# A change to a kernel

A Trainium2 kernel in raw Bass. Each change is traced through the code before it is run; then its result is given, and at the end why.

## The inputs

The reference program's inputs, by name, type and shape:

~~~text
x: float32 [8, 256, 128]
ctx_1024: float32 [8, 256, 128]
mask_Bx1xSxS2_ik1: int32 [8, 1, 256, 256]
L0_attn_w_qkv: float32 [384, 128]
L0_attn_w_out: float32 [128, 128]
L0_attn_fc_code: float32 [1, 16, 2, 8]
L0_xattn_igate_kernel: float32 [384, 4]
L0_xattn_igate_bias: float32 [4]
L0_xattn_fgate_kernel: float32 [384, 4]
L0_xattn_fgate_bias: float32 [4]
L0_xattn_rms_scale: float32 [32]
L0_ffn_W_fc: float32 [512, 128]
L0_ffn_ln_w: float32 [512]
L0_ffn_ln_b: float32 [512]
L0_ffn_W_proj: float32 [128, 512]
L1_attn_norm_w: float32 [128]
L1_attn_norm_b: float32 [128]
L1_attn_in_w: float32 [256, 128]
L1_attn_in_b: float32 [256]
L1_attn_conv_w: float32 [128, 1, 3]
L1_attn_conv_b: float32 [128]
L1_attn_dt_w: float32 [64, 128]
L1_attn_dt_b: float32 [64]
L1_attn_b_w: float32 [64, 128]
L1_attn_b_b: float32 [64]
L1_attn_c_w: float32 [64, 128]
L1_attn_c_b: float32 [64]
L1_attn_a_log: float32 [64]
L1_attn_d: float32 [128]
L1_attn_out_w: float32 [128, 192]
L1_attn_out_b: float32 [128]
L1_xattn_Wk: float32 [128, 128]
L1_xattn_bk: float32 [128]
L1_xattn_Wq: float32 [128, 128]
L1_xattn_bq: float32 [128]
L1_xattn_Wv: float32 [128, 128]
L1_xattn_bv: float32 [128]
L1_xattn_W1: float32 [128, 512]
L1_xattn_b1: float32 [512]
L1_xattn_W2: float32 [512, 128]
L1_xattn_b2: float32 [128]
L1_ffn_W_in: float32 [21840, 128]
L1_ffn_b_in: float32 [21840]
L1_ffn_W_out: float32 [128, 21840]
L2_attn_Wq: float32 [128, 128]
L2_attn_Wk: float32 [128, 128]
L2_attn_Wv: float32 [128, 128]
L2_attn_Wo: float32 [128, 128]
L2_xattn_Wv: float32 [8, 8]
L2_xattn_Wk: float32 [8, 8]
L2_xattn_Wq: float32 [8, 8]
L2_xattn_Wo: float32 [128, 128]
L2_xattn_bo: float32 [128]
L2_ffn_router_w: float32 [128, 8]
L2_ffn_router_b: float32 [8]
L2_ffn_sw1: float32 [128, 256]
L2_ffn_sb1: float32 [256]
L2_ffn_sw2: float32 [256, 128]
L2_ffn_sb2: float32 [128]
L2_ffn_rw1: float32 [8, 128, 256]
L2_ffn_rb1: float32 [8, 256]
L2_ffn_rw2: float32 [8, 256, 128]
L2_ffn_rb2: float32 [8, 128]
L3_attn_W_dq: float32 [32, 128]
L3_attn_W_uq: float32 [128, 32]
L3_attn_W_dkv: float32 [32, 128]
L3_attn_W_uk: float32 [128, 32]
L3_attn_W_uv: float32 [128, 32]
L3_attn_W_o: float32 [128, 128]
L3_xattn_Wq1: float32 [128, 128]
L3_xattn_Wk1: float32 [128, 128]
L3_xattn_Wv1: float32 [128, 128]
L3_xattn_Wq2: float32 [128, 128]
L3_xattn_Wk2: float32 [128, 128]
L3_xattn_Wv2: float32 [128, 128]
L3_xattn_fc1_w: float32 [128, 128]
L3_xattn_fc1_b: float32 [128]
L3_xattn_fc2_w: float32 [128, 128]
L3_xattn_fc2_b: float32 [128]
L3_xattn_ln1_g: float32 [128]
L3_xattn_ln1_b: float32 [128]
L3_xattn_ln2_g: float32 [128]
L3_xattn_ln2_b: float32 [128]
L3_xattn_ln3_g: float32 [128]
L3_xattn_ln3_b: float32 [128]
L3_ffn_w_ln1: float32 [128]
L3_ffn_Wq: float32 [128, 1024]
L3_ffn_Wkva: float32 [128, 48]
L3_ffn_Wkvb: float32 [16, 512]
L3_ffn_Wo: float32 [1024, 128]
L3_ffn_w_ln2: float32 [128]
L3_ffn_Wgate: float32 [128, 8]
L3_ffn_expert_bias: float32 [8]
L3_ffn_Wg: float32 [8, 128, 64]
L3_ffn_Wu: float32 [8, 128, 64]
L3_ffn_Wd: float32 [8, 64, 128]
L3_ffn_sWg: float32 [1, 128, 64]
L3_ffn_sWu: float32 [1, 128, 64]
L3_ffn_sWd: float32 [1, 64, 128]
~~~

## The kernel

This version passes the check below. Parts that the changes do not touch are left out, as marked.

~~~python
from contextlib import ExitStack
import numpy as np
import concourse.bass as bass
from concourse import mybir
F32 = mybir.dt.float32
BF16 = mybir.dt.bfloat16
I32 = mybir.dt.int32
U32 = mybir.dt.uint32
ALU = mybir.AluOpType
ACT = mybir.ActivationFunctionType
AX = mybir.AxisListType
P = 128
B = 8
T = 256
D = 128
NT = B * T // P
TILES = 4
COLS = TILES * P
TURNS = NT // TILES
SEQS = TILES * P // T
HALVES = T // P
LN_EPS = 1e-5
class Chain:
    def __init__(self, eng, sem, turn=0, per_turn=0):
        self.eng, self.sem, self.base, self.per_turn, self.n = eng, sem, turn * per_turn, per_turn, 0
    def __call__(self, step):
        self.n += 1
        step.then_inc(self.sem, 1)
        self.eng.wait_ge(self.sem, self.base + self.n)
    def end(self):
        assert self.n == self.per_turn, f"{self.sem} counts {self.n} steps in a turn"
def tiles_of(x, turn, j=None):
# ... lines 33 to 38 stand in the diff
def aggregate(v, g, tiles):
    for n in tiles:
        last = v.bn_aggr(g.next_moments[:, n, :], g.x_stats[:, n, :])
    return last
def invert_deviations(pool, g):
    pool.wait_ge(g.aggregated, 1)
    pool.tensor_tensor(g.next_rstd[:, :], g.next_moments[:, :, 1], g.eps.broadcast_to([P, NT]), ALU.add).then_inc(g.variance_shifted, 1)
    pool.wait_ge(g.variance_shifted, 1)
    pool.tensor_tensor(g.next_rstd[:, :], g.next_rstd[:, :], g.minus_half[:, :], ALU.pow).then_inc(g.rstd_made, 1)
    pool.wait_ge(g.rstd_made, 1)
def normalise(v, g, t, dst):
    for j in range(TILES):
        n = bass.ds(t * TILES + j, 1)
        last = v.tensor_scalar(dst[:, j, :], tiles_of(g.x, t, j), g.moments[:, n, 0:1].rearrange("p n o -> p (n o)"),
                               g.rstd[:, n], ALU.subtract, ALU.mult)
    return last
def take_stats(v, g, t):
    for j in range(TILES):
        last = v.bn_stats(g.x_stats[:, bass.ds(t * TILES + j, 1), :].rearrange("p n s -> p (n s)"), tiles_of(g.x, t, j))
    return last
def layer0_attention(nc, g, w):
    HEAD, CODES = 8, 2
    SCALE = HEAD ** -0.5
    with ExitStack() as ctx:
        sb = lambda n, s, d=F32: ctx.enter_context(nc.sbuf_tensor("a0_" + n, s, d))
        ps = lambda n, s, d=F32: ctx.enter_context(nc.psum_tensor("a0_" + n, s, d))
        sem = lambda n: g.semaphore(nc, ctx, "a0_" + n)
        code_mix = sb("code_mix", [P, CODES, P])
        w_code = sb("w_code", [P, 2 * CODES, P])
        xn = sb("xn", [P, TILES, D])
        xnT = sb("xnT", [P, COLS])
        key_max = sb("key_max", [P, CODES * SEQS])
        q0 = sb("q0", [P, COLS])
        q_max = sb("q_max", [P, COLS])
        q_exp = sb("q_exp", [P, CODES, COLS])
        q_sum = sb("q_sum", [P, COLS])
        denominator = sb("denominator", [P, COLS])
        key_exp = sb("key_exp", [P, CODES, COLS])
        kv = sb("kv", [P, CODES, COLS])
        key_cum = sb("key_cum", [P, CODES, COLS])
        kv_cum = sb("kv_cum", [P, CODES, COLS])
        mixT = sb("mixT", [P, COLS])
        ps_t = ps("ps_t", [P, COLS])
        ps_q = ps("ps_q", [P, CODES, COLS])
        ps_k = ps("ps_k", [P, CODES, COLS])
        ps_v = ps("ps_v", [P, COLS])
        ps_o = ps("ps_o", [P, TILES, D])
# ... lines 86 to 94 left out
        BOUNDS = g.seq_starts[:, 0:CODES * COLS]
# ... lines 96 to 111 left out
        def _(v):
# ... lines 113 to 130 left out
            def finish(t):
                of = slice(t * TILES, (t + 1) * TILES)
                v.wait_ge(out_made, t + 1)
                v.tensor_tensor(g.x[:, of, :], g.x[:, of, :], ps_o[:, :, :], ALU.add).then_inc(added, 1)
# ... lines 135 to 139 left out
            def turn(t):
# ... lines 141 to 152 left out
                v.tensor_tensor(kv[:, :, :], key_exp[:, :, :],
                                ps_v[:, :].rearrange("p (o t) -> p o t", o=1).broadcast_to([P, CODES, COLS]), ALU.mult)\
# ... lines 155 to 181 left out
        def _(pe):
            pe.wait_ge(mixed, 1)
            for i, nat in enumerate((w["wq"], w["wk"])):
                for c in range(CODES):
                    last = pe.matmul(ps_o[:, 2 * i + c, :], nat, code_mix[:, c, :], start=True, stop=True)
            last.then_inc(w_made, 1)
            pe.wait_ge(w_ready, 1)
            def turn_tokens(t):
                pe.wait_ge(xn_ready, t + 1)
                for j in range(TILES):
                    last = pe.transpose(ps_t[:, j * P:(j + 1) * P], xn[:, j, :], g.ident)
# ... lines 193 to 204 left out
            def project_out(t):
                pe.wait_ge(mix_ready, t + 1)
                pe.wait_ge(added, t)
                for j in range(TILES):
                    last = pe.matmul(ps_o[:, j, :], mixT[:, j * P:(j + 1) * P], w["woT"], start=True, stop=True)
# ... lines 210 to 217 left out
        @block.scalar
        def _(a):
            a.wait_ge(w_made, 1)
            a.activation(w_code[:, :, :], ps_o[:, :, :], ACT.Copy).then_inc(w_ready, 1)
            def copy_tokens(t):
                a.wait_ge(xT_made, t + 1)
                a.activation(xnT[:, :], ps_t[:, :], ACT.Copy).then_inc(xnT_ready, 1)
            def turn(t, is_last):
                a.wait_ge(qkv_made, t + 1)
                a.activation(q0[:, :], ps_q[:, 0, :], ACT.Copy).then_inc(q0_ready, 1)
                a.wait_ge(max_ready, t + 1)
                for c in range(CODES):
                    for s in range(SEQS):
                        i = c * SEQS + s
                        last = a.activation(key_exp[:, c, s * T:(s + 1) * T], ps_k[:, c, s * T:(s + 1) * T], ACT.Exp,
                                            bias=key_max[:, i:i + 1])
                last.then_inc(key_ready, 1)
                a.wait_ge(qsub_ready, t + 1)
                a.activation(q_exp[:, :, :], q_exp[:, :, :], ACT.Exp).then_inc(qexp_ready, 1)
                if not is_last:
                    copy_tokens(t + 1)
            copy_tokens(0)
            for t in range(TURNS):
                turn(t, t == TURNS - 1)
def layer0_mlstm(nc, g, w):
    NH, HD = 4, 32
    V1 = HD + 1
    WIDE = T + P
    ALL = NT * P
    UNITS = B
    ROWS = UNITS * NH
    PIECES = 3
    I_AT = 32
    APART = 2 * ROWS + NH
    with ExitStack() as ctx:
        sb = lambda n, s, d=F32: ctx.enter_context(nc.sbuf_tensor("x0_" + n, s, d))
        ps = lambda n, s, d=F32: ctx.enter_context(nc.psum_tensor("x0_" + n, s, d))
        sem = lambda n: g.semaphore(nc, ctx, "x0_" + n)
        v_ones = sb("v_ones", [P, NT, NH, V1])
        xn, xnT = sb("xn", [P, 2, TILES, D]), sb("xnT", [P, ALL])
        gates_x, gates_c = (sb(n, [P, UNITS * APART]) for n in ("gates_x", "gates_c"))
        f_gate, f_log, f_sum = (sb(n, [ROWS, T]) for n in ("f_gate", "f_log", "f_sum"))
        g_rows, m_rows, least = (sb(n, [ROWS, T]) for n in ("g_rows", "m_rows", "least"))
        ones, zeros = sb("ones", [ROWS, T]), sb("zeros", [ROWS, T])
        m_rest, m_mid = sb("m_rest", [ROWS, T]), sb("m_mid", [ROWS, T], BF16)
        m_pieces, minus_pick = sb("m_pieces", [PIECES * ROWS, T], BF16), sb("minus_pick", [PIECES * ROWS, ROWS], BF16)
        all_cols = sb("all_cols", [P, NT, 2, NH])
        decay = sb("decay", [P, 2, NH, WIDE])
        weight = sb("weight", [P, 2, NH, WIDE])
        norm = sb("norm", [P, HALVES, NH])
        heads = sb("heads", [P, NT, NH, HD])
        squares = sb("squares", [P, 2, HALVES, NH, HD])
        power = sb("power", [P, NT, NH])
        rms_row, warm = sb("rms_row", [P, HD]), sb("warm", [P, 1])
        ps_t = ps("ps_t", [P, COLS])
        ps_m = ps("ps_m", [P, NH, T])
        ps_kq = ps("ps_kq", [P, NH, 512])
        ps_o = ps("ps_o", [P, 512])
        ps_g = ps_kq[:, 0, 0:T]
        ps_turn = (ps_t[:, :], ps_kq[:, 1, :])
        out_places = tuple(a[:, 0:HALVES * NH * V1].rearrange("p (j h d) -> p j h d", j=HALVES, h=NH) for a in (ps_o, ps_t))
        cols_ps = ps_t[:, 0:2 * HALVES * ROWS].rearrange("p (k j r) -> p k j r", k=2, j=HALVES)
        steps, v_ready = sem("steps"), sem("v_ready")
        xn_ready, xT_made, xnT_ready, gates_made = sem("xn_ready"), sem("xT_made"), sem("xnT_ready"), sem("gates_made")
        gates_ready, weights_ready, gate_steps = sem("gates_ready"), sem("weights_ready"), sem("gate_steps")
        flog_ready, sum_ready, least_ready = sem("flog_ready"), sem("sum_ready"), sem("least_ready")
        pieces_made, pieces_ready, g_ready = sem("pieces_made"), sem("pieces_ready"), sem("g_ready")
        cols_made, cols_ready = sem("cols_made"), sem("cols_ready")
        max_made, masked, decay_ready = sem("max_made"), sem("masked"), sem("decay_ready")
        kq_made, weighted, out_made, scaled = sem("kq_made"), sem("weighted"), sem("out_made"), sem("scaled")
# ... lines 288 to 296 left out
        def _(pool):
# ... lines 298 to 304 left out
            for n in range(UNITS):
                flat = heads[:, n * HALVES:(n + 1) * HALVES, :, :].rearrange("p j h d -> p (j h) d")
                pool.wait_ge(scaled, n + 1)
# ... lines 308 to 318 left out
        def _(v):
# ... lines 320 to 340 left out
            v.memset(v_ones[:, :, :, HD:V1], 1.0)
# ... lines 342 to 377 left out
            def make_heads(n):
                out_of = out_places[n % 2]
                v.wait_ge(out_made, n + 1)
                if n >= 1:
                    v.wait_ge(scaled, n)
# ... lines 383 to 388 left out
                last.then_inc(scaled, 1)
# ... lines 390 to 436 left out
        def _(pe):
# ... lines 438 to 464 left out
                for half in range(HALVES):
                    last = pe.matmul(cols_ps[:, k, half, :], rows[:, half * P:(half + 1) * P], g.ident[0:ROWS, 0:ROWS],
                                     start=True, stop=True)
                return last
            def scores(n):
                for pair in range(NH // 2):
                    if n >= 1:
                        pe.wait_ge(weighted, 2 * (n - 1) + pair + 1)
                    for half, part, at, queries in ((0, slice(0, T), 0, T), (1, slice(T, WIDE), P, P)):
                        for h in (2 * pair, 2 * pair + 1):
                            rows = slice(HD * h, HD * (h + 1))
                            last = pe.matmul(ps_kq[:, h, part], g.ctxT[rows, n * T + half * P:n * T + (half + 1) * P],
                                             xnT[rows, n * T + at:n * T + at + queries], start=True, stop=True)
                    last.then_inc(kq_made, 1)
            def spread_maxima(n):
                if n >= 1:
                    pe.wait_ge(masked, n)
                for h in range(NH):
                    last = pe.matmul(ps_m[:, h, :], minus_pick[:, n * NH + h:n * NH + h + 1].broadcast_to([PIECES * ROWS, P]), m_pieces[:, :], start=True, stop=True)
                last.then_inc(max_made, 1)
            def outputs(n):
                pe.wait_ge(weighted, 2 * n + 2)
                if n == 0:
                    pe.wait_ge(v_ready, 1)
                    pe.wait_ge(cols_ready, 1)
                if n >= 2:
                    pe.wait_ge(scaled, n - 1)
                out_of = out_places[n % 2]
                for h in range(NH):
                    value = lambda half: v_ones[:, n * HALVES + half, h, :]
                    pe.matmul(out_of[:, 0, h, :], weight[:, n % 2, h, 0:P], value(0), start=True, stop=True)
# ... lines 496 to 514 stand in the diff
        @block.scalar
        def _(a):
            a.wait_ge(g.loaded["L0_xattn"], 16)
            for k in range(PIECES):
                rows = slice(k * ROWS, (k + 1) * ROWS)
                last = a.activation(minus_pick[rows, :], g.ident[rows, rows], ACT.Copy, scale=-1.0)
            last.then_inc(picks_ready, 1)
            for t in range(TURNS):
                a.wait_ge(xT_made, t + 1)
                a.activation(xnT[:, t * COLS:(t + 1) * COLS], ps_turn[t % 2], ACT.Copy).then_inc(xnT_ready, 1)
            a.activation(warm[:, :], w["rms_eps"], ACT.Exp)
            a.wait_ge(gates_made, 1)
            a.activation(f_gate[:, :], ps_g[0:ROWS, :], ACT.Identity, bias=w["fbias"])
            a.activation(g_rows[:, :], ps_g[I_AT:I_AT + ROWS, :], ACT.Identity, bias=w["ibias"]).then_inc(gates_ready, 1)
            step = Chain(a, act_steps)
            a.wait_ge(gates_ready, 1)
            step(a.activation(f_log[:, :], f_gate[:, :], ACT.Abs))
            step(a.activation(f_log[:, :], f_log[:, :], ACT.Exp, scale=-1.0))
            a.activation(f_log[:, :], f_log[:, :], ACT.Ln, bias=1.0).then_inc(flog_ready, 1)
            a.wait_ge(sum_ready, 1)
            a.activation(least[:, :], least[:, :], ACT.Exp, scale=-1.0).then_inc(least_ready, 1)
            a.wait_ge(pieces_made, 1)
            a.activation(m_pieces[ROWS:2 * ROWS, :], m_mid[:, :], ACT.Copy)
            a.wait_ge(pieces_made, 2)
            a.activation(m_pieces[2 * ROWS:3 * ROWS, :], m_rest[:, :], ACT.Copy).then_inc(pieces_ready, 1)
            a.wait_ge(cols_ready, 1)
            for n in range(UNITS):
                a.wait_ge(masked, n + 1)
                for h in range(NH):
                    for half, part in enumerate((slice(0, T), slice(T, WIDE))):
                        last = a.activation(decay[:, n % 2, h, part], decay[:, n % 2, h, part], ACT.Exp,
                                            bias=all_cols[:, n * HALVES + half, 0, h:h + 1])
                last.then_inc(decay_ready, 1)
def layer0_ternary_ffn(nc, g, w):
# ... lines 549 to 551 left out
    with ExitStack() as ctx:
        sb = lambda n, s, d=F32: ctx.enter_context(nc.sbuf_tensor("f0_" + n, s, d))
        ps = lambda n, s, d=F32: ctx.enter_context(nc.psum_tensor("f0_" + n, s, d))
# ... lines 555 to 557 left out
        xn, xnT = sb("xn", [P, 2, TILES, D]), sb("xnT", [P, 2, COLS])
# ... lines 559 to 561 left out
        hT = sb("hT", [P, 2, CHUNKS, COLS])
        ps_t = ps("ps_t", [P, COLS])
        ps_h = ps("ps_h", [P, TILES, HID])
        ps_hT = ps("ps_hT", [P, 2, COLS])
        ps_o = ps("ps_o", [P, TILES, D])
# ... lines 567 to 589 left out
        def _(v):
# ... lines 591 to 600 left out
            def copy_tokens(t):
# ... lines 602 to 604 left out
                v.tensor_copy(xnT[:, t % 2, :], ps_t[:, :]).then_inc(xnT_ready, 1)
# ... lines 606 to 615 left out
            step(v.tensor_scalar(gamma[:, :], ps_o[:, 0, 0:2], 1.0 / (P * HID), 1e-6, ALU.mult, ALU.add))
# ... lines 617 to 634 left out
            def add(t):
                v.wait_ge(out_made, t + 1)
                v.tensor_tensor(tiles_of(g.x, t), tiles_of(g.x, t), ps_o[:, :, :], ALU.add).then_inc(added, 1)
# ... lines 638 to 659 left out
        def _(pe):
            pe.wait_ge(g.loaded["L0_ffn"], 16)
            pe.wait_ge(prep, 1)
            pe.matmul(ps_o[:, 0, 0:2], g.ones, total[:, :], start=True, stop=True).then_inc(totals_made, 1)
            def turn_tokens(t):
                pe.wait_ge(xn_ready, t + 1)
                pe.wait_ge(xnT_ready, t)
                for j in range(TILES):
                    last = pe.transpose(ps_t[:, j * P:(j + 1) * P], xn[:, t % 2, j, :], g.ident)
# ... lines 669 to 684 left out
            def project_out(t):
                pe.wait_ge(added, t)
                pe.wait_ge(hT_ready, (t + 1) * CHUNKS)
                for j in range(TILES):
                    for c in range(CHUNKS):
                        last = pe.matmul(ps_o[:, j, :], hT[:, t % 2, c, j * P:(j + 1) * P], ternary[:, 1, c * P:(c + 1) * P],
# ... lines 691 to 708 left out
        def _(a):
            a.wait_ge(xT_made, 1)
            a.activation(xnT[:, 0, :], ps_t[:, :], ACT.Copy).then_inc(xnT_ready, 1)
# ... lines 712 to 729 left out
def layer1_state_space(nc, g, w):
    S = 64
    PAD = T + 2
    BIAS_K, BIAS_AT = 96, 32
    with ExitStack() as ctx:
        sb = lambda n, s, d=F32: ctx.enter_context(nc.sbuf_tensor("a1_" + n, s, d))
        ps = lambda n, s, d=F32: ctx.enter_context(nc.psum_tensor("a1_" + n, s, d))
# ... lines 737 to 740 left out
        xn, xnT = sb("xn", [P, TILES, D]), sb("xnT", [P, COLS])
        proj, conv = sb("proj", [P, SEQS, PAD]), sb("conv", [P, 2, SEQS, T])
        bias_rows, ones_rows, b_rest = sb("bias_rows", [BIAS_K, D], BF16), sb("ones_rows", [BIAS_K, P], BF16), sb("b_rest", [1, 2, D])
        zT = sb("zT", [P, COLS])
        pre, absolute, soft, decay, gate_b, gate_c = (
            sb(n, [S, COLS]) for n in ("pre", "absolute", "soft", "decay", "gate_b", "gate_c"))
        states = sb("states", [S, 2, COLS])
        ps_t, ps_x, ps_z, ps_dtc, ps_b = (ps(n, [P, COLS]) for n in ("ps_t", "ps_x", "ps_z", "ps_dtc", "ps_b"))
        ps_o = ps("ps_o", [P, TILES, D])
# ... lines 750 to 776 left out
        def _(v):
# ... lines 778 to 809 left out
            def add(t):
                v.wait_ge(out_made, t + 1)
                v.wait_ge(summed, t + 1)
                v.tensor_tensor(tiles_of(g.x, t), tiles_of(g.x, t), ps_o[:, :, :], ALU.add).then_inc(added, 1)
# ... lines 814 to 850 left out
        def _(pe):
            pe.wait_ge(g.loaded["L1_attn"], 16)
            def turn_tokens(t):
                pe.wait_ge(xn_ready, t + 1)
                for j in range(TILES):
                    last = pe.transpose(ps_t[:, j * P:(j + 1) * P], xn[:, j, :], g.ident)
# ... lines 857 to 866 left out
            def project_out(t, tiles):
# ... lines 868 to 873 left out
                for j in tiles:
                    s, c = divmod(j * P, T)
                    pe.matmul(ps_o[:, j, :], conv[:, t % 2, s, c:c + P], out_d[:, :], start=True, stop=False)
                    pe.matmul(ps_o[:, j, :], states[:, t % 2, j * P:(j + 1) * P], w["out_yT"], start=False, stop=False)
                    last = pe.matmul(ps_o[:, j, :], ones_rows[:, :], bias_rows[:, :], start=False, stop=True)
# ... lines 879 to 894 left out
        def _(a):
            a.wait_ge(g.loaded["L1_attn"], 16)
            a.activation(rate[:, 0:1], w["a_log"], ACT.Exp).then_inc(rate_exp, 1)
            def shift_tokens(t):
                a.wait_ge(xT_made, t + 1)
                a.activation(xnT[:, :], ps_t[:, :], ACT.Identity, scale=w["norm_w"], bias=w["norm_b"]).then_inc(xnT_ready, 1)
# ... lines 901 to 933 left out
def attention16(nc, g, w, name, tag, scale, from_x, causal, values_from_x=False, tail=None):
    NH, HD = 16, 8
# ... lines 936 to 940 left out
    V1 = 32
# ... lines 942 to 952 left out
    with ExitStack() as ctx:
        sb = lambda n, s, d=F32: ctx.enter_context(nc.sbuf_tensor(tag + n, s, d))
        ps = lambda n, s, d=F32: ctx.enter_context(nc.psum_tensor(tag + n, s, d))
# ... lines 956 to 961 left out
        v_ones = sb("v_ones", [P, KEPT, HALVES, NH, V1])
# ... lines 963 to 967 left out
        hT = sb("hT", [P, 2, 4, COLS]) if tail == "mlp" else None
# ... lines 969 to 975 left out
        ps_o, ps_p = ps("ps_o", [P, 512]), ps("ps_p", [P, 512])
# ... lines 977 to 1002 left out
        for slot in slots:
# ... lines 1004 to 1089 left out
        def _(v):
# ... lines 1091 to 1123 left out
            def divide(n):
                u, group = divmod(n, GROUPS)
                of = ps_o[:, 0:T].rearrange("p (j i d) -> p j i d", j=HALVES, i=SIDE)
# ... lines 1127 to 1174 left out
            if tail == "mlp":
                for t in range(TURNS):
                    of = slice(t * TILES, (t + 1) * TILES)
                    v.wait_ge(mlp_made, t + 1)
                    v.tensor_tensor(g.x[:, of, :], g.x[:, of, :], (ps_p, ps_o)[t % 2][:, :].rearrange("p (j d) -> p j d", j=TILES),
# ... lines 1180 to 1193 left out
        def _(pe):
# ... lines 1195 to 1201 left out
            def take_sum_bank(kind, of):
# ... lines 1203 to 1206 left out
                return ps_o[:, :]
# ... lines 1208 to 1266 left out
            def weigh(n):
# ... lines 1268 to 1272 left out
                for half, (a, at) in enumerate(((0, 0), (P if causal else 0, T))):
                    for i in range(SIDE):
                        r = 2 * n + i // 2
                        last = pe.matmul(out[V1 * i:V1 * (i + 1), a:T], v_ones[:, u % KEPT, half, SIDE * group + i, :],
# ... lines 1277 to 1340 left out
            def down(t):
# ... lines 1342 to 1344 left out
                for j in range(TILES):
                    out = (ps_p, ps_o)[t % 2][:, j * P:(j + 1) * P]
# ... lines 1347 to 1359 left out
        def _(a):
# ... lines 1361 to 1385 left out
            def take_sums(n):
# ... lines 1387 to 1389 left out
                a.activation(sumsT[:, n % 2, :], ps_o[:, 0:T], ACT.Copy).then_inc(sums_ready, 1)
# ... lines 1391 to 1427 left out
def layer3_latent_attention(nc, g, w):
    with ExitStack() as ctx:
        sb = lambda n, s, d=F32: ctx.enter_context(nc.sbuf_tensor("a3_" + n, s, d))
# ... lines 1431 to 1463 left out
def layer2_attention(nc, g, w):
    SCALE = D ** -0.5
    WIDE = T + P
    with ExitStack() as ctx:
        sb = lambda n, s, d=F32: ctx.enter_context(nc.sbuf_tensor("a2_" + n, s, d))
        ps = lambda n, s, d=F32: ctx.enter_context(nc.psum_tensor("a2_" + n, s, d))
        sem = lambda n: g.semaphore(nc, ctx, "a2_" + n)
        w_vo, ident16, mask16 = sb("w_vo", [P, D]), sb("ident16", [P, P], BF16), sb("mask16", [P, P], BF16)
        xn, xnT = sb("xn", [P, TILES, D]), sb("xnT", [P, 2, COLS])
        qk, values = sb("qk", [P, 2, COLS]), sb("values", [P, 2, TILES, D])
        minus_max, sums, inverse = sb("minus_max", [P, TILES]), sb("sums", [P, TILES]), sb("inverse", [P, TILES])
        probs, probsT = sb("probs", [P, TILES, T]), sb("probsT", [P, SEQS, WIDE])
        ps_t, ps_qk, ps_v = ps("ps_t", [P, COLS]), ps("ps_qk", [P, 2, COLS]), ps("ps_v", [P, TILES, D])
# ... lines 1477 to 1491 left out
        def _(v):
# ... lines 1493 to 1496 left out
            v.tensor_copy(w_vo[:, :], ps_t[:, 0:D]).then_inc(w_ready, 1)
# ... lines 1498 to 1549 left out
        def _(pe):
            pe.wait_ge(g.loaded["L2_attn"], 16)
            pe.matmul(ps_t[:, 0:D], w["wvT"], w["wo"], start=True, stop=True).then_inc(w_made, 1)
            pe.wait_ge(w_ready, 1)
            def turn_tokens(t):
# ... lines 1555 to 1557 left out
                for j in range(TILES):
                    last = pe.transpose(ps_t[:, j * P:(j + 1) * P], xn[:, j, :], g.ident)
# ... lines 1560 to 1621 left out
        def _(a):
            def copy_tokens(t):
# ... lines 1624 to 1626 left out
                a.activation(xnT[:, t % 2, :], ps_t[:, :], ACT.Copy).then_inc(xnT_ready, 1)
# ... lines 1628 to 1656 left out
def top_two(v, step, scratch, probs, top, rest, chosen):
    E = chosen.shape[2]
# ... lines 1659 to 1670 left out
def layer2_experts(nc, g, w):
    E, CH = 8, 2
    ITEMS = E + 1
    CHUNKS = ITEMS * CH
    with ExitStack() as ctx:
        sb = lambda n, s, d=F32: ctx.enter_context(nc.sbuf_tensor("f2_" + n, s, d))
        ps = lambda n, s, d=F32: ctx.enter_context(nc.psum_tensor("f2_" + n, s, d))
        sem = lambda n: g.semaphore(nc, ctx, "f2_" + n)
        xn, xnT = sb("xn", [P, TILES, D]), sb("xnT", [P, COLS])
# ... lines 1680 to 1682 left out
        chosenT = sb("chosenT", [E, COLS])
        hT = sb("hT", [P, 4, COLS])
        ps_t, ps_r = ps("ps_t", [P, COLS]), ps("ps_r", [P, TILES, E])
        ps_h, ps_y = ps("ps_h", [P, 2, COLS]), ps("ps_y", [P, 2, TILES, D])
# ... lines 1687 to 1740 left out
        def _(pe):
# ... lines 1742 to 1760 left out
            def turn_tokens(t):
                pe.wait_ge(xn_ready, t + 1)
                pe.wait_ge(chosenT_ready, t)
                for j in range(TILES):
                    last = pe.transpose(ps_t[:, j * P:(j + 1) * P], xn[:, j, :], g.ident)
                last.then_inc(xT_made, 1)
            def turn(t, is_last):
# ... lines 1768 to 1773 left out
                for e in range(ITEMS + 1):
# ... lines 1775 to 1777 left out
                    if e == 5:
                        pe.wait_ge(chosen_ready, t + 1)
                        for j in range(TILES):
                            last = pe.matmul(ps_t[0:E, j * P:(j + 1) * P], chosen[:, j, :], g.ident, start=True, stop=True)
# ... lines 1782 to 1791 left out
        def _(a):
            a.wait_ge(g.loaded["L2_ffn"], 16)
            def copy_tokens(t):
                a.wait_ge(xT_made, t + 1)
                a.wait_ge(up_made, t * CHUNKS)
                a.activation(xnT[:, :], ps_t[:, :], ACT.Copy).then_inc(xnT_ready, 1)
            def turn(t, is_last):
                for i in range(CHUNKS):
# ... lines 1800 to 1805 left out
                    if i == 12:
                        a.wait_ge(chosenT_made, t + 1)
                        a.activation(chosenT[:, :], ps_t[0:E, :], ACT.Copy).then_inc(chosenT_ready, 1)
# ... lines 1809 to 1814 left out
def layer3_block(nc, g, w):
    SCALE = 8 ** -0.5
    SELF, CROSS, MLP = 0, 1, 2
    HIDE = -1e30
    UNITS = B
    ITEMS = [(kind, u) for kind in (SELF, CROSS, MLP) for u in range(UNITS)]
# ... lines 1821 to 1823 left out
    with ExitStack() as ctx:
        sb = lambda n, s, d=F32: ctx.enter_context(nc.sbuf_tensor("x3_" + n, s, d))
        ps = lambda n, s, d=F32: ctx.enter_context(nc.psum_tensor("x3_" + n, s, d))
# ... lines 1827 to 1837 left out
        ps_t, ps_a, ps_v, ps_p, ps_z, ps_c = (ps(n, [P, 512]) for n in ("ps_t", "ps_a", "ps_v", "ps_p", "ps_z", "ps_c"))
        ps_s = ps("ps_s", [P, 2, HALVES, T])
        ready = [sem(f"ready{kind}") for kind in (SELF, CROSS, MLP)]
        (tT_made, tT_ready, qkv_made, qk_ready, v_ready, scored, counted, count_made, counts_ready, mask_ready,
         max_ready, exped, pT_made, pT_ready, z_made, attended, var_ready, rstd_ready, h_made, h_ready, y_made, y_added,
         x_added, stats_taken, steps, pool_steps, const_ready) = (
            sem(n) for n in ("tT_made", "tT_ready", "qkv_made", "qk_ready", "v_ready", "scored", "counted", "count_made",
                             "counts_ready", "mask_ready", "max_ready", "exped", "pT_made", "pT_ready", "z_made", "attended",
# ... lines 1846 to 1849 left out
        cols = lambda u: slice(u * T, (u + 1) * T)
        item_at = lambda n: ITEMS[n] if 0 <= n < len(ITEMS) else None
        attends_at = lambda n: n if item_at(n) and item_at(n)[0] != MLP else None
        mlp_at = lambda n: n if item_at(n) and item_at(n)[0] == MLP else None
        att_no = {n: i for i, n in enumerate(n for n in range(len(ITEMS)) if attends_at(n) is not None)}
        mlp_no = {n: i for i, n in enumerate(n for n in range(len(ITEMS)) if mlp_at(n) is not None)}
        measured, z_uses = [], []
        for slot in SLOTS:
# ... lines 1858 to 1860 left out
            if attends_at(slot - 2) is not None:
# ... lines 1862 to 1868 left out
        def _(pool):
# ... lines 1870 to 1878 left out
            def make_mask(n):
                i = att_no[n]
                pool.wait_ge(counts_ready, i + 1)
# ... lines 1882 to 1886 left out
            for slot in SLOTS:
                if attends_at(slot - 1) is not None and ITEMS[slot - 1][0] == SELF:
# ... lines 1889 to 1891 left out
                if attends_at(slot - 2) is not None:
# ... lines 1893 to 1895 left out
        def _(v):
# ... lines 1897 to 1903 left out
            def count_keys(n):
                i = att_no[n]
# ... lines 1906 to 1908 left out
            def take_count(n):
                i = att_no[n]
                v.wait_ge(count_made, i + 1)
                step(v.tensor_copy(counts[:, i % 2:i % 2 + 1], ps_c[:, 0:1]))
                v.tensor_scalar(hidden[:, i % 2, :], w["key_index"], counts[:, i % 2:i % 2 + 1], HIDE, ALU.is_ge, ALU.mult)\
                    .then_inc(counts_ready, 1)
            def mask_scores(n):
                i, u = att_no[n], ITEMS[n][1]
# ... lines 1917 to 1919 left out
                else:
                    v.wait_ge(counts_ready, i + 1)
# ... lines 1922 to 1934 left out
            def add_attended(n):
                i, u = att_no[n], ITEMS[n][1]
# ... lines 1937 to 1981 left out
            for slot in SLOTS:
                if attends_at(slot - 1) is not None:
                    count_keys(slot - 1)
                if attends_at(slot - 3) is not None:
# ... lines 1986 to 1988 left out
                if attends_at(slot - 1) is not None:
# ... lines 1990 to 1994 left out
                if attends_at(slot - 1) is not None:
# ... lines 1996 to 1998 left out
                if attends_at(slot - 2) is not None:
# ... lines 2000 to 2003 left out
        def _(pe):
            pe.wait_ge(g.loaded["L3_xattn"], 16)
            def transpose(n):
# ... lines 2007 to 2010 left out
                for half in range(HALVES):
                    last = pe.transpose(ps_t[:, half * P:(half + 1) * P], tokens[:, u * HALVES + half, :], g.ident)
                last.then_inc(tT_made, 1)
            def wait_for_first_bank(n):
                if attends_at(n - 1) is not None:
                    pe.wait_ge(qk_ready, att_no[n - 1] + 1)
                elif mlp_at(n - 1) is not None:
                    pe.wait_ge(h_ready, mlp_no[n - 1] + 1)
            def project(n):
# ... lines 2020 to 2022 left out
                if att_no[n] >= 1:
                    pe.wait_ge(v_ready, att_no[n])
                keys_from = tokensT[:, n % 2, :] if kind == SELF else g.ctxT[:, cols(u)]
# ... lines 2026 to 2031 left out
            def score(n):
                i = att_no[n]
# ... lines 2034 to 2040 left out
            def spread_count(n):
                i = att_no[n]
                pe.wait_ge(counted, i + 1)
                if i >= 1:
                    pe.wait_ge(counts_ready, i)
                pe.matmul(ps_c[:, 0:1], g.ones[0:1, 0:P], count[:, :], start=True, stop=True).then_inc(count_made, 1)
            def turn_probs(n):
                i, kind = att_no[n], ITEMS[n][0]
# ... lines 2049 to 2056 left out
            def wait_for_sums_bank(n):
                i = z_uses.index(n)
                if i >= 1:
# ... lines 2060 to 2062 left out
                    else:
                        pe.wait_ge(attended, att_no[before] + 1)
            def weigh(n):
                i, kind = att_no[n], ITEMS[n][0]
# ... lines 2067 to 2073 left out
                                         values[:, i % KEPT, half, :], start=half == 0, stop=half == halves[-1])
                last.then_inc(z_made, 1)
            def up(n):
                pe.wait_ge(tT_ready, n + 1)
                wait_for_first_bank(n)
                pe.matmul(ps_a[:, 0:T], w["fc1"], tokensT[:, n % 2, :], start=True, stop=True).then_inc(h_made, 1)
            def down(n):
                i = mlp_no[n]
                pe.wait_ge(h_ready, i + 1)
                wait_for_sums_bank(n)
                for half in range(HALVES):
                    at = slice(half * P, (half + 1) * P)
                    pe.matmul(ps_z[:, at], hT[:, i % 2, at], w["fc2"], start=True, stop=False)
                    last = pe.matmul(ps_z[:, at], g.ones[0:1, 0:P], w["fc2_b"], start=False, stop=True)
                last.then_inc(y_made, 1)
            transpose(0)
            for slot in SLOTS:
                if attends_at(slot - 2) is not None:
                    turn_probs(slot - 2)
                if mlp_at(slot - 1) is not None:
                    down(slot - 1)
                if mlp_at(slot) is not None:
                    up(slot)
                if attends_at(slot - 1) is not None:
                    spread_count(slot - 1)
                if slot == ITEMS.index((CROSS, 0)):
                    pe.wait_ge(g.loaded["context"], 32)
                if attends_at(slot) is not None:
                    project(slot)
                if attends_at(slot - 2) is not None:
                    weigh(slot - 2)
                if attends_at(slot) is not None:
# ... lines 2106 to 2111 stand in the diff
                a.wait_ge(tT_made, n + 1)
                if mlp_at(n - 2) is not None:
                    a.wait_ge(h_made, mlp_no[n - 2] + 1)
                a.activation(tokensT[:, n % 2, :], ps_t[:, 0:T], ACT.Copy).then_inc(tT_ready, 1)
            def take_projections(n):
                i = att_no[n]
                a.wait_ge(qkv_made, i + 1)
                if i >= 2:
                    a.wait_ge(scored, i - 1)
                a.activation(qk[:, i % 2, :, :].rearrange("p i t -> p (i t)"), ps_a[:, :], ACT.Copy).then_inc(qk_ready, 1)
                if i >= KEPT:
                    a.wait_ge(z_made, i - KEPT + 1)
                a.activation(values[:, i % KEPT, :, :].rearrange("p j d -> p (j d)"), ps_v[:, 0:T], ACT.Copy).then_inc(v_ready, 1)
            def exponentials(n):
                i, u = att_no[n], ITEMS[n][1]
                a.wait_ge(max_ready, i + 1)
                for half in range(HALVES):
                    j = u * HALVES + half
                    last = a.activation(scores[:, i % 2, half, :], scores[:, i % 2, half, :], ACT.Exp, scale=SCALE,
                                        bias=minus_max[:, j:j + 1], accum_out=sums[:, j:j + 1])
                last.then_inc(exped, 1)
            def take_probs(n):
                i = att_no[n]
                a.wait_ge(pT_made, i + 1)
                if i >= 2:
                    a.wait_ge(z_made, i - 1)
                if ITEMS[n][0] == SELF:
                    a.activation(probsT[:, i % 2, 0:T], ps_p[:, 0:T], ACT.Copy)
                    a.activation(probsT[:, i % 2, T + P:2 * T], ps_p[:, T + P:2 * T], ACT.Copy).then_inc(pT_ready, 1)
                else:
                    a.activation(probsT[:, i % 2, :], ps_p[:, :], ACT.Copy).then_inc(pT_ready, 1)
            take_tokens(0)
            for slot in SLOTS:
                if attends_at(slot - 2) is not None:
                    take_probs(slot - 2)
                if attends_at(slot) is not None:
# ... lines 2148 to 2150 left out
                if attends_at(slot - 1) is not None:
# ... lines 2152 to 2158 left out
def layer1_trees(nc, g, w):
# ... lines 2160 to 2164 left out
    LOW = DEPTH + 1 - DENSE
# ... lines 2166 to 2169 left out
    with ExitStack() as ctx:
        sb = lambda n, s, d=F32: ctx.enter_context(nc.sbuf_tensor("f1_" + n, s, d))
        ps = lambda n, s, d=F32: ctx.enter_context(nc.psum_tensor("f1_" + n, s, d))
# ... lines 2173 to 2186 left out
        ps_t, ps_in, ps_d, ps_o = ps("ps_t", [P, 512]), ps("ps_in", [P, 3, 512]), ps("ps_d", [P, 4, D]), ps("ps_o", [P, LOW, 4, D])
        (xn_ready, xT_made, xnT_ready, in_made, act_ready, masked, mT_made, mT_ready, index_ready, dots_ready,
         low_ready, scaled, dense_summed, summed, dense_added, stats_taken, steps) = (
            sem(n) for n in ("xn_ready", "xT_made", "xnT_ready", "in_made", "act_ready", "masked", "mT_made", "mT_ready",
                             "index_ready", "dots_ready", "low_ready", "scaled", "dense_summed", "summed", "dense_added",
# ... lines 2192 to 2248 left out
        def _(v):
# ... lines 2250 to 2335 left out
            def add_low(low, u):
# ... lines 2337 to 2340 left out
                v.tensor_tensor(g.x[:, tiles_in(u), :], g.x[:, tiles_in(u), :], ps_o[:, low, 0:HALVES, :], ALU.add)\
# ... lines 2342 to 2387 left out
        def _(pe):
            pe.wait_ge(g.loaded["L1_ffn"], 16)
            def transpose_x(u):
# ... lines 2391 to 2393 left out
                for j in range(HALVES):
                    last = pe.transpose(ps_t[:, j * P:(j + 1) * P], xn[:, u % KEPT, j, :], g.ident)
# ... lines 2396 to 2427 left out
            def sum_low(low, u, j):
                pe.wait_ge(scaled, order_at[low, u, j] + 1)
                if u > 0 and j == 0:
                    pe.wait_ge(added[low], u)
                for k in range(TREES * FAN):
                    tree, f = divmod(k, FAN)
                    last = pe.matmul(ps_o[:, low, j, :], g.ident, rows[:, place(u, j), tree, OUT + f * D:OUT + (f + 1) * D],
# ... lines 2435 to 2470 left out
        def _(a):
            def take_xT(u):
# ... lines 2473 to 2475 left out
                a.activation(xnT[:, :], ps_t[:, 0:T], ACT.Copy).then_inc(xnT_ready, 1)
# ... lines 2477 to 2494 left out
            def scale_rows(low, u, j):
# ... lines 2496 to 2500 left out
                last.then_inc(scaled, 1)
# ... lines 2502 to 2534 left out
def layer3_rotary(nc, g, w, hid, hid_stats):
    NH, PLAIN, HD, LATENTS = 16, 32, 64, 16
# ... lines 2537 to 2546 left out
    with ExitStack() as ctx:
        sb = lambda n, s, d=F32: ctx.enter_context(nc.sbuf_tensor("r3_" + n, s, d))
        ps = lambda n, s, d=F32: ctx.enter_context(nc.psum_tensor("r3_" + n, s, d))
# ... lines 2550 to 2553 left out
        scaled, featuresT = sb("scaled", [P, HALVES, D]), sb("featuresT", [P, 2, T])
# ... lines 2555 to 2562 left out
        ps_o, ps_b, ps_p = ps("ps_o", [P, 512]), ps("ps_b", [P, 512]), ps("ps_p", [P, 2, 512])
# ... lines 2564 to 2586 left out
        for slot in slots:
# ... lines 2588 to 2645 left out
        def _(v):
# ... lines 2647 to 2656 left out
            def scale_tokens(u):
                v.wait_ge(features_made, u)
                for half in range(HALVES):
                    n = u * HALVES + half
                    last = v.tensor_scalar(scaled[:, half, :], g.x[:, n, :], g.moments[:, n, 0:1], column(factor, n),
# ... lines 2662 to 2713 left out
            for slot in slots:
                r = slot - BEHIND
                if slot == FIRST + 1:
                    v.wait_ge(w_made, 8)
                    v.tensor_copy(w_q[:, :, 0:LATENTS], ps_o[:, 0:NH * LATENTS].rearrange("p (h r) -> p h r", h=NH))
# ... lines 2719 to 2733 left out
        def _(pe):
            pe.wait_ge(g.loaded["L3_ffn"], 16)
            for j in range(4):
                rows = slice(PLAIN * j, PLAIN * (j + 1))
                for c in range(NH // 4):
                    h = 4 * c + j
                    last = pe.matmul(ps_o[:, h * LATENTS:(h + 1) * LATENTS], w["q_plainT"][rows, c * P:(c + 1) * P],
# ... lines 2741 to 2759 left out
            def turn_tokens(u):
                out = take_projection_bank("features", u)
                pe.wait_ge(scaled_ready, u + 1)
                for half in range(HALVES):
                    last = pe.transpose(out[:, half * P:(half + 1) * P], scaled[:, half, :], g.ident)
# ... lines 2765 to 2812 left out
            def weigh(n):
# ... lines 2814 to 2818 left out
                for half, (a, at) in enumerate(((0, 0), (P, T))):
                    for i in range(SIDE):
                        r = 2 * n + i // 2
                        last = pe.matmul(ps_o[PLAIN * i:PLAIN * (i + 1), a:T], latents[:, u % RINGS, half, :],
# ... lines 2823 to 2878 left out
        def _(a):
# ... lines 2880 to 2908 left out
            def take_sums(n):
# ... lines 2910 to 2912 left out
                a.activation(sumsT[:, n % 2, :], ps_o[:, 0:T], ACT.Copy).then_inc(sums_ready, 1)
# ... lines 2914 to 2932 left out
def layer3_routed(nc, g, w, hid, hid_stats):
    E, HIDDEN, CHUNKS = 8, 64, 5
    ALL = E * HIDDEN
    WIDTH = (E + 1) * HIDDEN
    with ExitStack() as ctx:
        sb = lambda n, s, d=F32: ctx.enter_context(nc.sbuf_tensor("e3_" + n, s, d))
        ps = lambda n, s, d=F32: ctx.enter_context(nc.psum_tensor("e3_" + n, s, d))
# ... lines 2940 to 2942 left out
        scaled, featuresT = sb("scaled", [P, 2, TILES, D]), sb("featuresT", [P, NT, P])
# ... lines 2944 to 2949 left out
        ps_t, ps_y = ps("ps_t", [P, 2, 512]), ps("ps_y", [P, 512])
# ... lines 2951 to 2979 left out
        def _(v):
# ... lines 2981 to 2988 left out
            for t in range(TURNS):
                if t >= 2:
                    v.wait_ge(xT_made, t - 1)
                for j in range(TILES):
                    n = t * TILES + j
                    last = v.tensor_scalar(scaled[:, t % 2, j, :], hid[:, n, :], column(rms, n), None, ALU.mult)
# ... lines 2995 to 3033 left out
        def _(pe):
            for t in range(TURNS):
# ... lines 3036 to 3038 left out
                for j in range(TILES):
                    last = pe.transpose(ps_t[:, t % 2, j * P:(j + 1) * P], scaled[:, t % 2, j, :], g.ident)
# ... lines 3041 to 3059 left out
            def down(n):
# ... lines 3061 to 3064 left out
                for c in range(CHUNKS):
                    rows = min(P, WIDTH - c * P)
                    last = pe.transpose(ps_t[0:rows, c // 4, c % 4 * P:(c % 4 + 1) * P], hidden[:, n % 2, c * P:c * P + rows], g.ident)
# ... lines 3068 to 3086 left out
        def _(a):
            for t in range(TURNS):
                a.wait_ge(xT_made, t + 1)
                a.activation(featuresT[:, t * TILES:(t + 1) * TILES, :].rearrange("p n d -> p (n d)"), ps_t[:, t % 2, :], ACT.Copy,
# ... lines 3091 to 3102 left out
            def take_hidden(n):
# ... lines 3104 to 3106 left out
                a.activation(hiddenT[:, 0:4, :].rearrange("p c k -> p (c k)"), ps_t[:, 0, :], ACT.Copy)
                a.activation(hiddenT[0:HIDDEN, 4, :], ps_t[0:HIDDEN, 1, 0:P], ACT.Copy).then_inc(hT_ready, 1)
# ... lines 3109 to 3114 left out
def layer3_rotary_experts(nc, g, w):
    with ExitStack() as ctx:
        hid = ctx.enter_context(nc.sbuf_tensor("f3_hid", [P, NT, D], F32))
        hid_stats = ctx.enter_context(nc.sbuf_tensor("f3_hid_stats", [P, NT, 6], F32))
# ... lines 3119 to 3279 left out
def packed(parts):
    where, cols, at = {}, [], 0
    for name, p in parts.items():
# ... lines 3283 to 3286 left out
        cols.append(full)
        at += p.shape[1]
    return np.ascontiguousarray(np.concatenate(cols, axis=1)), where
def arrays_of(inputs, names):
    a = {k: np.asarray(v) for k, v in inputs.items()}
    arrays, where = {}, {}
    for name, parts in layouts(a).items():
        if name == "shared" or name in names:
            arrays["w_" + name], where[name] = packed(parts)
    ctx = a["ctx_1024"].reshape(NT, P, D)
    arrays["ctx"] = np.ascontiguousarray(ctx)
    arrays["ctxT"] = np.ascontiguousarray(ctx.reshape(NT * P, D).T)
    arrays["tree_table"] = np.ascontiguousarray(np.concatenate([
        a["L1_ffn_W_in"].reshape(TREES * NODES, FAN * D), a["L1_ffn_W_out"].T.reshape(TREES * NODES, FAN * D),
        a["L1_ffn_b_in"].reshape(TREES * NODES, FAN)], axis=1))
    mask = a["mask_Bx1xSxS2_ik1"].reshape(B, T, T)
    arrays["mask_qk"] = np.ascontiguousarray(mask.reshape(NT, P, T))
    arrays["mask_kq"] = np.ascontiguousarray(mask.transpose(0, 2, 1).reshape(NT, P, T))
    arrays["x"] = np.ascontiguousarray(a["x"].reshape(NT, P, D))
    return arrays, where
def program(nc, arrays, where, names):
    dram = {k: nc.dram_tensor(k, v.shape, mybir.dt.from_np(v.dtype), kind="ExternalInput").ap() for k, v in arrays.items()}
    out = nc.dram_tensor("out", (NT, P, D), F32, kind="ExternalOutput").ap()
    build(nc, dram, where, out, names)
class Shared:
    def __init__(self):
        self.semaphores = []
    def semaphore(self, nc, ctx, name):
        s = ctx.enter_context(nc.semaphore(name))
        self.semaphores.append(s)
        return s
def build(nc, dram, where, out, names):
    with ExitStack() as ctx:
        g = Shared()
# ... lines 3321 to 3326 stand in the diff
        tiles, g.loaded, weights = {}, {}, {}
        width = lambda name: dram["w_" + name].shape[1]
        slots = [ctx.enter_context(nc.sbuf_tensor(f"weights{k}", [P, max(map(width, names[k::2]), default=1)], F32))
                 for k in range(2)]
        shared_sb = ctx.enter_context(nc.sbuf_tensor("shared_sb", [P, width("shared")], F32))
        for name, parts in where.items():
            tiles[name] = shared_sb if name == "shared" else slots[names.index(name) % 2]
            g.loaded[name] = ctx.enter_context(nc.semaphore("loaded_" + name))
            weights[name] = {k: tiles[name][0:r, c:c + n] for k, (r, c, n) in parts.items()}
        g.ident, g.head_blocks, g.seq_starts = (weights["shared"][k] for k in ("ident", "head_blocks", "seq_starts"))
        g.eps, g.ones = weights["shared"]["eps"], weights["shared"]["ones"]
        g.x_stats = ctx.enter_context(nc.sbuf_tensor("x_stats", [P, NT, 6], F32))
        moments = [ctx.enter_context(nc.sbuf_tensor(f"moments{k}", [P, NT, 2], F32)) for k in range(2)]
        rstd = [ctx.enter_context(nc.sbuf_tensor(f"rstd{k}", [P, NT], F32)) for k in range(2)]
        g.tree_table = dram["tree_table"]
        g.mask_qk, g.mask_kq = dram["mask_qk"], dram["mask_kq"]
        g.ctx = ctx.enter_context(nc.sbuf_tensor("ctx_tokens", [P, NT, D], F32))
        g.ctxT = ctx.enter_context(nc.sbuf_tensor("ctx_features", [P, NT * P], F32))
        g.loaded["context"] = ctx.enter_context(nc.semaphore("loaded_context"))
        def load(sp, name):
            sp.dma_start(tiles[name][:, 0:width(name)], dram["w_" + name]).then_inc(g.loaded[name], 16)
        with nc.Block() as block:
            @block.sync
            def _(sp):
                load(sp, "shared")
                load(sp, names[0])
                for t in range(TURNS):
                    of = slice(t * TILES, (t + 1) * TILES)
                    sp.dma_start(g.x[:, of, :], dram["x"][of, :, :].rearrange("n p d -> p n d")).then_inc(g.x_loaded[t], 16)
                sp.dma_start(g.ctx[:, :, :], dram["ctx"].rearrange("n p d -> p n d")).then_inc(g.loaded["context"], 16)
                sp.dma_start(g.ctxT[:, :], dram["ctxT"]).then_inc(g.loaded["context"], 16)
# ... lines 3358 to 3364 stand in the diff
            g.rstd, g.next_rstd = rstd[i % 2], rstd[1 - i % 2]
            g.load_next = (lambda sp, name=names[i + 1]: load(sp, name)) if i + 1 < len(names) else (lambda sp: None)
            with ExitStack() as measured:
                g.aggregated, g.variance_shifted, g.rstd_made = (
                    g.semaphore(nc, measured, f"{name}_{n}") for n in ("aggregated", "variance_shifted", "rstd_made"))
                LAYERS[name](nc, g, weights[name])
            g.used_before, g.semaphores = g.semaphores, []
        with nc.Block() as block:
            @block.sync
            def _(sp):
                sp.dma_start(out.rearrange("n p d -> p n d"), g.x[:, :, :]).then_inc(stored, 16)
                sp.wait_ge(stored, 16)
def result(out):
    return out.reshape(B, T, D)
def kernel(**inputs):
    import concourse.bacc as bacc
    from concourse.bass_utils import run_bass_kernel_spmd
    nc = bacc.Bacc("TRN2", target_bir_lowering=False, num_devices=1)
    arrays, where = arrays_of(inputs, LAYER_NAMES)
    program(nc, arrays, where, LAYER_NAMES)
    r = run_bass_kernel_spmd(nc, [arrays], core_ids=[0])
    return result(r.results[0]["out"])
~~~

## The check

Each version is built for the chip and then run in the instruction-level simulator with its race detector on. The run must end, and the outputs must be finite and agree with the reference within bounds. A version can fail by a data race, a semaphore race, a deadlock, NaN or inf, wrong values, a read of memory that it has not written, or a refusal by the build. The simulator fills memory that was never written with NaN and refuses most reads of bytes that still belong to an earlier tile. The race detector takes semaphore waits and drains, with what follows from them, as order. Queue order serves between TensorE's matmuls and transposes, except in the row-tile case below; on another engine it does not order a compute instruction's write after an earlier compute instruction's read, whatever the distance. It also counts as data races, when nothing orders them, two engines on one PSUM bank and 32-partition quadrant, reads included; two matmuls from different row tiles of one tiling mode into one bank and quadrant; and two Pool instructions in which different Q7 cores both read or both write the same 16 partitions, the cores being counted from each operand's start partition. A wait on an engine's compute instruction covers its earlier compute instructions. Most reads of SBUF or PSUM bytes last written under another tensor's name are refused, padding included.

## Change 1, to the kernel above

~~~diff
--- before.py
+++ after.py
@@ -33,6 +33,9 @@
     if j is None:
         return x[:, bass.ds(turn * TILES, TILES), :]
     return x[:, bass.ds(turn * TILES + j, 1), :].rearrange("p o d -> p (o d)")
+def fill_wait(pe, g, out, cols, times):
+    for _ in range(times):
+        pe.matmul(out, g.filler[:, 0:P], g.filler[:, 0:cols], start=True, stop=True)
 def tidy(sp, g):
     for s in g.used_before:
         sp.sem_clear(s)
@@ -496,19 +499,29 @@
                     pe.matmul(out_of[:, 1, h, :], weight[:, n % 2, h, P:T], value(0), start=True, stop=False)
                     last = pe.matmul(out_of[:, 1, h, :], weight[:, n % 2, h, T:WIDE], value(1), start=False, stop=True)
                 last.then_inc(out_made, 1)
+            out_banks = (ps_o, ps_t)
+            fill = lambda n, times: fill_wait(pe, g, out_banks[n % 2][:, :], COLS, times)
+            fill(0, 4)
             pe.wait_ge(gates_ready, 1)
             scores(0)
+            fill(0, 8)
             pe.wait_ge(g_ready, 1)
             columns(0, g_rows)
+            fill(0, 12)
             pe.wait_ge(picks_ready, 1)
             pe.wait_ge(pieces_ready, 1)
             spread_maxima(0)
+            fill(0, 4)
             pe.wait_ge(least_ready, 1)
             columns(1, least).then_inc(cols_made, 1)
             spread_maxima(1)
+            fill(0, 8)
             for n in range(UNITS):
                 if n + 2 < UNITS:
                     spread_maxima(n + 2)
+                if n >= 2:
+                    pe.wait_ge(scaled, n - 1)
+                fill(n, 10)
                 if n + 1 < UNITS:
                     scores(n + 1)
                 outputs(n)
@@ -2106,6 +2119,9 @@
                     score(slot)
                 if item_at(slot + 1):
                     transpose(slot + 1)
+                if attends_at(slot - 1) is not None:
+                    pe.wait_ge(counts_ready, att_no[slot - 1] + 1)
+                fill_wait(pe, g, ps_c[:, :], 512, 5)
         @block.scalar
         def _(a):
             def take_tokens(n):
@@ -3321,6 +3337,7 @@
         g.x = ctx.enter_context(nc.sbuf_tensor("x_tokens", [P, NT, D], F32))
         g.x_loaded = [ctx.enter_context(nc.semaphore(f"x_loaded{t}")) for t in range(TURNS)]
         g.minus_half = ctx.enter_context(nc.sbuf_tensor("minus_half", [P, NT], F32))
+        g.filler = ctx.enter_context(nc.sbuf_tensor("filler", [P, 512], BF16))
         g.gathered = [ctx.enter_context(nc.semaphore(f"gathered{j}")) for j in range(TILES + 1)]
         halves_set = ctx.enter_context(nc.semaphore("halves_set"))
         stored = ctx.enter_context(nc.semaphore("stored"))
@@ -3358,7 +3375,8 @@
             @block.gpsimd
             def _(pool):
                 pool.memset(g.minus_half[:, :], -0.5).then_inc(halves_set, 1)
-                pool.wait_ge(halves_set, 1)
+                pool.memset(g.filler[:, :], 0.0).then_inc(halves_set, 1)
+                pool.wait_ge(halves_set, 2)
         g.used_before = []
         for i, name in enumerate(names):
             g.moments, g.next_moments = moments[i % 2], moments[1 - i % 2]
~~~

### Trace

1. Hunks in order.
 - `fill_wait(pe, g, out, cols, times)`: repeated matmuls, stationary `g.filler[:, 0:P]`, moving `g.filler[:, 0:cols]`, start and stop set.
 - `layer0_mlstm`, PE: `out_banks = (ps_o, ps_t)`. Fills of 4, 8, 12, 4 and 8 go into `ps_o` between the preparatory steps. In the unit loop there is a new wait `scaled >= n - 1` for n >= 2, then ten fills into bank n % 2, ahead of `scores(n + 1)`.
 - `layer3_block`, PE: at the end of each slot a wait on `counts_ready` when slot-1 attends, then five fills of all 512 columns of `ps_c`.
 - `build`: new SBUF tensor `filler`, [128, 512] bf16.
 - First block, Pool: second memset, second increment of `halves_set`, wait raised from 1 to 2.

2. Are the filler matmul's operands legal? The stationary operand is 128x128 bf16 and the moving one 128x512 bf16, at the moving limit. The output is 128x512 fp32, which is 2048 bytes, one bank. In `layer0_mlstm`, `ps_o` is `[P, 512]` and `ps_t` is `[P, COLS]` with COLS = 4*128 = 512. In `layer3_block`, `ps_c` is `[P, 512]`. Accumulation is in fp32 PSUM. SBUF grows by 1 KiB per partition; the layer totals cannot be formed from the printed lines.

3. Who writes `filler` before PE reads it? `pool.memset(g.filler[:, :], 0.0).then_inc(halves_set, 1)` covers all 512 columns in the first block, and `pool.wait_ge(halves_set, 2)` holds Pool until both memsets are complete. PE first reads it in a later block and waits on no semaphore of its own for it. Does a block's end order engines? The last block's `sp.dma_start(out..., g.x[:, :, :])` reads `g.x` with no wait at all after vector adds in the preceding block. Clearing `g.used_before` through `tidy` rests on the same ordering. So the block boundary carries that order, and Pool reaches it only after value 2.

4. Could `halves_set` be a semaphore race? Two increments come from one engine, and value 2 needs both. The semaphore is local to `build`, and only these lines use it. The two memsets write different tensors, each from partition 0, so each Q7 core keeps to its own 16 partitions.

5. mLSTM, fills before the loop. All use n = 0, hence `ps_o`. The printed users of `ps_o` are `out_places[0]` only: `ps_g` and the second turn bank sit in `ps_kq`, `cols_ps` in `ps_t`. The first reader is `make_heads(0)`, behind `v.wait_ge(out_made, n + 1)`, raised after `outputs(0)`. Nothing reads `ps_o` while those 36 fills run.

6. Loop, bank hazards by hand.
 - n = 0: ten fills to `ps_o`; then `scores(1)`; `outputs(0)` waits `v_ready` and `cols_ready`.
 - n = 1: ten fills to `ps_t`, without a new wait. `ps_t` earlier held the token transposes (read by ScalarE into `xnT`) and `cols_ps`. PE has already passed `cols_ready >= 1` in `outputs(0)`, so the columns have been taken; `gates_ready` lies after ScalarE's `xnT` copies in its own stream. The original `outputs(1)` wrote `ps_t` at nearly this place, and only `scores(2)` lies between.
 - n = 2: `scaled >= 1` means `make_heads(0)` has read `ps_o`, then fills.
 - n = 7: `scaled >= 6` means `make_heads(5)` has read `ps_t`.
 A wait on the final vector instruction covers the earlier ones, so every read of the bank comes before its fills.

7. Do fills damage the sums? Each filler matmul writes zeros with start set, and no accumulation group in that bank is open then: `outputs(n-2)` closed with `stop=True`. The Trainium skill's PSUM page says a `first_mm` matmul clears the bits of the bank and overwrites. `outputs(n)` then starts each region with `start=True`, so old bits and zeros do not reach a result.

8. Row tiles. `scores` uses K = 32 rows but writes `ps_kq`, never a filled bank. `columns` uses K = 32 into `ps_t`, and the `cols_ready` wait separates it from fill(1). Filler and `outputs` are both K = 128, so TensorE queue order serves.

9. Can the moved wait deadlock? `scaled >= n-1` formerly came after `scores(n + 1)`; now it comes before. The danger is a vector engine that needs `kq_made` of unit n+1 before `make_heads(n-2)`. That would mean weighting n+1 ahead of heads n-2, a lag of three units. The vector's loop is left out. From printed lines, `out_made` for unit n-2 was issued two iterations earlier, `scores(n)` one iteration earlier, and `spread_maxima(n + 2)` still precedes the wait. `weight` has two slots by `n % 2`, which suits a lag of one or two. No printed line shows the need for scores n+1.

10. `layer3_block`, bank `ps_c`. Writer: `spread_count` into column 0. Reader: `take_count`, `step(v.tensor_copy(counts..., ps_c[:, 0:1]))`, followed by the tensor_scalar raising `counts_ready`.
 - Slot 0: slot-1 is no item; fills meet an unused bank.
 - Slot 1: `spread_count(0)`, then the wait `counts_ready >= 1`, then fills after the read.
 - Slot 15: `att_no[14] + 1 = 15`, the same shape.
 - Slot 16 waits for 16, the last cross unit. Later slots have no attending slot-1, and no reader is left.

11. Can this wait hang? After the fills of slot n+1, PE's next work is `turn_probs(n)` in slot n+2, which takes the exponentials of unit n. Those follow `max_ready`, hence `mask_scores(n)`, whose printed branch waits `counts_ready >= i+1`; the other kind gets its mask from Pool's `make_mask`, which waits the same value. PE therefore already needed that count before doing anything further, and nothing moves behind a wait that formerly fed it. `count_made` itself was issued earlier in the slot.

12. Fill (K = 128) followed by next slot's `spread_count` (K = 1) on one bank, no semaphore between. Are these conflicting row tiles? The rule concerns different row tiles of one tiling mode; a full-height matmul and a one-row one are different modes. `down` likewise puts an `hT` matmul and a K = 1 bias matmul into `ps_z`. The start flag of `spread_count` overwrites column 0 anyway.

13. Weighing: no fault is found. The riskiest new access is the fill of `ps_o`/`ps_t` at n >= 2 with its earlier wait; `pe.wait_ge(scaled, n - 1)` closes the hazard. What remains is the unseen vector order and SBUF space. The forecast is that the version passes.

Verdict before the run: it passes the check (chance of passing: 88 in 100).

### Result

The version passed the check. It also gave the right result on a Trainium2 chip.

## Why change 1 passed

A near version failed with a data race:

~~~text
PsumBankConflict: PSUM bank conflict (core 0): DVE READ(x0_ps_o) and the earlier PE WRITE(x0_ps_o) both use PSUM bank 7, partitions 0-31, and nothing orders them: the earlier instruction is PE instruction #248 and engine DVE is only synchronized with PE instructions through #228.
Prior Instruction I-1148 :  PE Matmult out=[dt.float32@x0_ps_o_set+264:[[512, 128], [1, 248]]] in=[dt.bfloat16@filler_set:[[512, 128], [1, 248]], dt.bfloat16@filler_set:[[512, 128], [1, 128]]] start_tensor_calc=True stop_tensor_calc=True tile_size=(128, 128) tile_position=(0, 0) 
[cut]
~~~

From that version to this one:

~~~diff
--- before.py
+++ after.py
@@ -253,5 +253,4 @@
     I_AT = 32
     APART = 2 * ROWS + NH
-    OUT_COLS = HALVES * NH * V1
     with ExitStack() as ctx:
         sb = lambda n, s, d=F32: ctx.enter_context(nc.sbuf_tensor("x0_" + n, s, d))
@@ -501,25 +500,27 @@
                     last = pe.matmul(out_of[:, 1, h, :], weight[:, n % 2, h, T:WIDE], value(1), start=False, stop=True)
                 last.then_inc(out_made, 1)
-            def fill(times):
-                fill_wait(pe, g, ps_o[:, OUT_COLS:512], 512 - OUT_COLS, times)
-            fill(8)
+            out_banks = (ps_o, ps_t)
+            fill = lambda n, times: fill_wait(pe, g, out_banks[n % 2][:, :], COLS, times)
+            fill(0, 4)
             pe.wait_ge(gates_ready, 1)
             scores(0)
-            fill(16)
+            fill(0, 8)
             pe.wait_ge(g_ready, 1)
             columns(0, g_rows)
-            fill(24)
+            fill(0, 12)
             pe.wait_ge(picks_ready, 1)
             pe.wait_ge(pieces_ready, 1)
             spread_maxima(0)
-            fill(8)
+            fill(0, 4)
             pe.wait_ge(least_ready, 1)
             columns(1, least).then_inc(cols_made, 1)
             spread_maxima(1)
-            fill(16)
+            fill(0, 8)
             for n in range(UNITS):
                 if n + 2 < UNITS:
                     spread_maxima(n + 2)
-                fill(20)
+                if n >= 2:
+                    pe.wait_ge(scaled, n - 1)
+                fill(n, 10)
                 if n + 1 < UNITS:
                     scores(n + 1)
@@ -2119,5 +2120,7 @@
                 if item_at(slot + 1):
                     transpose(slot + 1)
-                fill_wait(pe, g, ps_c[:, 64:512], 448, 6)
+                if attends_at(slot - 1) is not None:
+                    pe.wait_ge(counts_ready, att_no[slot - 1] + 1)
+                fill_wait(pe, g, ps_c[:, :], 512, 5)
         @block.scalar
         def _(a):
~~~

The weak place is the unit loop, where filler matmuls write the banks that `make_heads` reads on VectorE. A filler that comes after the bank's last read and before `outputs(n)` starts there anew harms nothing by its value. What matters is that two engines may not use one PSUM bank and 32-partition quadrant unordered. The Trainium skill's PSUM page states this by bank and quadrant, not by address, and the message applies it.

The near version filled only `ps_o[:, OUT_COLS:512]`: 2\*4\*33 = 264, hence offset 264 and 248 columns, disjoint from the outputs. Its `fill(20)` had no wait and always used `ps_o`. The DVE read of `x0_ps_o` was ordered only through PE #228, while filler #248 wrote the same bank. The message does not name the unit. Likely it is `make_heads(0)` against the fill at n = 1: after the last matmul of `outputs(0)` come four of `spread_maxima(3)`, the last of them #228, then twenty fillers, so #248 would be the last of these.

Now `fill(n, 10)` uses `out_banks[n % 2]`. At n = 1 it writes `ps_t` while `ps_o` is read. From n = 2, `pe.wait_ge(scaled, n - 1)` means `make_heads(n - 2)` has left that bank. In `layer3_block` the same rule is met by the wait on `counts_ready` before the fills of `ps_c`; that pair alone was not run.

The trace in hindsight. Step 6 decided it: it followed the bank of each unit and showed that `scaled` reaches n - 1 only after `make_heads(n - 2)`. Step 10 did the same for `ps_c`. The recounts hold: 36 fills before the loop, `scaled` at 6 for n = 7, `counts_ready` at 16 in slot 16. Step 9 rested on the left-out vector loop, and step 11 on the left-out waits of `turn_probs` and part of `mask_scores`; the pass settles that neither added wait deadlocks. It also settles the space doubt of step 2, and the row-tile reading of step 12 as far as the checker goes; the chip run gave the right result.

To carry over. When dummy matmuls are added to keep TensorE busy, check each target bank and quadrant against every other engine's reads of it, at any columns, and find the wait that puts the last read before the fill.
